# A change to a kernel

A Trainium2 kernel in Tile for eight cores. Each change is traced through the code before it is run; then its result is given, and at the end why.

## The inputs

From the reference program:

~~~python
kernel_name = 'mk_adaln_ffn_d1_seqx_r4_6d815f'
~~~

The reference program's inputs, by name, type and shape, before any split over the cores:

~~~text
x: bfloat16 [64, 64, 256]
cond_512: bfloat16 [64, 128]
L0_cond_down_project: bfloat16 [256, 64]
L0_cond_down_gamma: bfloat16 [128, 64]
L0_cond_down_beta: bfloat16 [128, 64]
L0_cond_up_project: bfloat16 [64, 256]
L0_cond_up_gamma: bfloat16 [128, 256]
L0_cond_up_beta: bfloat16 [128, 256]
L0_ffn_attn_norm_w: bfloat16 [256]
L0_ffn_ffn_norm_w: bfloat16 [256]
L0_ffn_qkv_w: bfloat16 [256, 1536]
L0_ffn_qkv_b: bfloat16 [1536]
L0_ffn_proj_w: bfloat16 [1024, 256]
L0_ffn_proj_b: bfloat16 [256]
L0_ffn_attn_sink: bfloat16 [16]
L0_ffn_gate_w: bfloat16 [256, 32]
L0_ffn_gate_b: bfloat16 [32]
L0_ffn_W_up: bfloat16 [32, 256, 512]
L0_ffn_W_down: bfloat16 [32, 256, 256]
~~~

## The kernel

This version passes the check below.

~~~python
import numpy as np
import concourse.bass as bass
from concourse import mybir
from concourse.libnrt import PhysicalAddress, get_dma_mask_from_physical, logical_to_physical_core_id
BF = mybir.dt.bfloat16
F16 = mybir.dt.float16
F32 = mybir.dt.float32
AF = mybir.ActivationFunctionType
ALU = mybir.AluOpType
AX = mybir.AxisListType
def input_shard_spec():
    ax = ("core_a", "core_b", "hbm")
    return {"x": (ax, None, None), "cond_512": (ax, None)}
def const_tables():
    pos = np.arange(64, dtype=np.float32) / 32.0
    inv = (1.0 / 150000.0 ** (np.arange(0, 64, 2, dtype=np.float32) / 64.0)).astype(np.float32)
    f = inv[:, None] * pos[None, :]
    cos = np.repeat(np.cos(f), 2, axis=0)
    sin = np.repeat(np.sin(f), 2, axis=0)
    cos = np.concatenate([cos, cos], 0)
    sin = np.concatenate([sin, sin], 0)
    rope = np.stack([cos, sin, cos / 8, sin / 8, sin / 8, -cos / 8], 1)
    ident = np.eye(128, dtype=np.float32)
    q = np.arange(128) % 64
    mask = np.where(np.arange(64)[None, :] > q[:, None], -1e30, 0.0).astype(np.float32)
    tri = (np.arange(128)[:, None] < np.arange(32)[None, :]).astype(np.float32)
    ev = np.arange(128, dtype=np.float32)[:, None]
    iota = np.broadcast_to(np.arange(128, dtype=np.float32)[None, :], (128, 128))
    return np.concatenate([ident, rope.reshape(128, 384), mask, tri, ev, iota], 1).astype(np.float32)
def bc(ap, axis, n):
    a = ap.unsqueeze(axis)
    shp = list(a.shape)
    shp[axis] = n
    return a.to_broadcast(shp)
def kernel(tc, ins, outs):
    nc = tc.nc
    E = 32
    x, cond = ins["x"], ins["cond_512"]
    L = {k[3:]: v for k, v in ins.items() if k.startswith("L0_")}
    import contextlib
    with contextlib.ExitStack() as st:
        wp = st.enter_context(tc.sbuf_pool(name="wp", bufs=1))
        bp = st.enter_context(tc.sbuf_pool(name="bp", bufs=1))
        sp = st.enter_context(tc.sbuf_pool(name="sp", bufs=2))
        pp = st.enter_context(tc.psum_pool(name="pp", bufs=3))
        cur = [0]
        nc.scalar.preload_act_table_set("natural_log_exp_and_others") if hasattr(nc.scalar, "preload_act_table_set") else nc.preload_act_table_set("natural_log_exp_and_others")
        def bank(dt=F32, shape=(128, 512), g=None):
            return pp.tile(list(shape), dt, name=f"bk{cur[0] if g is None else g}")
        def W(shape, dt, name):
            return wp.tile(list(shape), dt, name=name)
        ya = pp.tile([128, 4, 256], F32, name="ya", bufs=1)
        ones = W([128, 128], BF, "ones")
        nc.vector.memset(ones[:], 1.0)
        for _ in range(7):
            nc.tensor.matmul(ya[:, 0:2, :].rearrange("p i n -> p (i n)"), ones[:], bc(ones[:], 1, 4), start=True, stop=True, skip_group_check=True)
        x_sb = bp.tile([128, 4, 256], BF, name="x_sb")
        cond_sb = W([8, 128], BF, "cond_sb")
        ctab = W([128, 128], F32, "ctab")
        ctr = bp.tile([128, 609], F32, name="big")
        dgb = W([128, 2, 64], BF, "dgb")
        ugb = W([128, 2, 256], BF, "ugb")
        pd = W([128, 2, 64], BF, "pd")
        pu = W([128, 256], BF, "pu")
        wq = W([128, 2, 512], BF, "wq")
        wqs = bp.tile([128, 4096], BF, name="yT")
        wqv = wqs[:, 0:2048].rearrange("p (k n) -> p k n", k=2)
        qbv = W([1, 256], BF, "qbv")
        wo = W([128, 8, 256], BF, "wo")
        wg = W([128, 2, 32], BF, "wg")
        gb = W([1, 32], BF, "gb")
        wup = W([128, E, 2, 512], BF, "wup")
        wdn = W([128, E, 2, 256], BF, "wdn")
        tabs = nc.inline_tensor(const_tables(), name="ctabs")
        qkvb = L["ffn_qkv_b"]
        vr = W([24, 64], BF, "vr")
        nr = W([6, 128], BF, "nr")
        srow = W([1, 16], BF, "srow")
        nc.sync.dma_start(out=x_sb[:], in_=x[:, :, :].flatten().rearrange("(i p d) -> p i d", p=128, d=256))
        nc.scalar.dma_start(out=cond_sb[:], in_=cond[:, :])
        nc.sync.dma_start(out=ctab[:, 0:128], in_=tabs[:, 0:128])
        nc.sync.dma_start(out=ctr[:], in_=tabs[:, 128:737])
        nc.scalar.dma_start(out=dgb[:, 0, :], in_=L["cond_down_gamma"][:, :])
        nc.scalar.dma_start(out=dgb[:, 1, :], in_=L["cond_down_beta"][:, :])
        nc.scalar.dma_start(out=pd[:], in_=L["cond_down_project"][:, :].rearrange("(k p) h -> p k h", p=128))
        nc.sync.dma_start(out=ugb[:, 0, :], in_=L["cond_up_gamma"][:, :])
        nc.sync.dma_start(out=ugb[:, 1, :], in_=L["cond_up_beta"][:, :])
        nc.sync.dma_start(out=pu[0:64, :], in_=L["cond_up_project"][:, :])
        nc.sync.dma_start(out=pu[64:128, :], in_=L["cond_up_project"][:, :])
        nc.sync.dma_start(out=wqv, in_=L["ffn_qkv_w"][:, 0:1024].rearrange("(k p) n -> p k n", p=128))
        nc.sync.dma_start(out=wq[:], in_=L["ffn_qkv_w"][:, 1024:1536].rearrange("(k p) n -> p k n", p=128))
        nc.gpsimd.dma_start(out=nr[0:2, :], in_=L["ffn_attn_norm_w"][:].rearrange("(k p) -> k p", p=128))
        nc.gpsimd.dma_start(out=nr[2:4, :], in_=L["ffn_ffn_norm_w"][:].rearrange("(k p) -> k p", p=128))
        nc.gpsimd.dma_start(out=nr[4:6, :], in_=L["ffn_proj_b"][:].rearrange("(k p) -> k p", p=128))
        nc.gpsimd.dma_start(out=vr[:], in_=qkvb[:].rearrange("(r d) -> r d", d=64))
        nc.gpsimd.dma_start(out=srow[:], in_=L["ffn_attn_sink"][:].unsqueeze(0))
        nc.gpsimd.dma_start(out=qbv[:], in_=qkvb[1280:1536].unsqueeze(0))
        nc.gpsimd.dma_start(out=gb[:], in_=L["ffn_gate_b"][:].unsqueeze(0))
        wov = L["ffn_proj_w"][:, :].rearrange("(g h r d) n -> h d g r n", g=2, h=2, r=4)
        for hh in range(2):
            for g in range(2):
                nc.sync.dma_start(out=wo[hh * 64:hh * 64 + 64, g * 4:g * 4 + 4, :], in_=wov[hh][:, g])
        nc.sync.dma_start(out=wg[:], in_=L["ffn_gate_w"][:, :].rearrange("(k p) n -> p k n", p=128))
        for e in range(0, E, 4):
            nc.sync.dma_start(out=wup[:, e:e + 4].rearrange("p e k n -> p (e k) n"),
                              in_=L["ffn_W_up"][e:e + 4].rearrange("e (k p) n -> p (e k) n", p=128))
            nc.sync.dma_start(out=wdn[:, e:e + 4].rearrange("p e k n -> p (e k) n"),
                              in_=L["ffn_W_down"][e:e + 4].rearrange("e (k p) n -> p (e k) n", p=128))
        idb = W([128, 128], BF, "idb")
        idh = W([128, 128], F16, "idh")
        rope = W([128, 6, 64], F16, "rope")
        maskt = W([128, 64], BF, "maskt")
        nc.vector.tensor_copy(idb[:], ctab[:, 0:128])
        nc.gpsimd.tensor_copy(idh[:], ctab[:, 0:128])
        nc.gpsimd.tensor_copy(rope[:].rearrange("p a b -> p (a b)"), ctr[:, 0:384])
        nc.gpsimd.tensor_copy(maskt[:], ctr[:, 384:448])
        S0, S1, S2, N1, ST = 20, 17, 13, 76, 4
        SS = S1 + S2
        trib = W([32, 32], BF, "trib")
        nc.gpsimd.tensor_copy(trib[:], ctr[0:32, 448:480])
        iop = W([32, N1], F32, "iop")
        nc.gpsimd.tensor_scalar(iop[:], ctr[0:32, 481:481 + N1], 1.0, None, op0=ALU.add)
        evb = W([32, 1], BF, "evb")
        nc.gpsimd.tensor_copy(evb[:], ctr[0:32, 480:481])
        tvb = W([32, 4], BF, "tvb")
        for i in range(4):
            nc.gpsimd.memset(tvb[:, i:i + 1], float(i))
        onesf = W([128, 128], F32, "onesf")
        nc.vector.memset(onesf[:], 1.0)
        nhalf = W([128, 1], F32, "nhalf")
        nc.vector.memset(nhalf[:], -0.5)
        vrr = W([24, 64], BF, "vrr")
        v2_ = vr[:].rearrange("p (j t) -> p t j", t=2)
        r2_ = vrr[:].rearrange("p (j t) -> p t j", t=2)
        nc.gpsimd.tensor_scalar(r2_[:, 0], v2_[:, 1], -1.0, None, op0=ALU.mult)
        nc.gpsimd.tensor_copy(r2_[:, 1], v2_[:, 0])
        wkr = W([128, 2, 256], BF, "wkr")
        for k in range(2):
            src = wq[:, k, 0:256].rearrange("p (j t) -> p t j", t=2)
            dst = wkr[:, k, :].rearrange("p (j t) -> p t j", t=2)
            nc.gpsimd.tensor_scalar(dst[:, 0], src[:, 1], -1.0, None, op0=ALU.mult)
            nc.gpsimd.tensor_copy(dst[:, 1], src[:, 0])
        wqp = W([128, 2, 8, 128], BF, "wqp")
        condT = W([128, 8], BF, "condT")
        t = bank(BF, (128, 1024))
        nc.tensor.transpose(t[:, 0:8], cond_sb[:], idb[0:8, 0:8])
        nc.vector.tensor_copy(condT[:], t[:, 0:8])
        xT = W([128, 2, 512], BF, "xT")
        t = bank(BF, (128, 1024))
        for k in range(2):
            for i in range(4):
                nc.tensor.transpose(t[:, k * 512 + i * 128:k * 512 + i * 128 + 128], x_sb[:, i, k * 128:k * 128 + 128], idb[:])
        for k in range(2):
            nc.scalar.copy(xT[:, k, :], t[:, k * 512:k * 512 + 512])
        cdx = sp.tile([128, 8, 64], BF, name=f"ab{cur[0]}", bufs=2)
        nc.vector.tensor_copy(cdx[:], bc(condT[:], 2, 64))
        wd = sp.tile([128, 2, 8, 64], BF, name=f"pT{cur[0]}", bufs=1)
        dbb = sp.tile([128, 8, 64], BF, name=f"kt{cur[0]}", bufs=2)
        for hb in range(2):
            t = bank()
            t4 = t[:].rearrange("p (b two h) -> p b two h", b=4, two=2)
            for b in range(4):
                bb = hb * 4 + b
                nc.tensor.matmul(t[:, b * 128:b * 128 + 128], condT[:, bb:bb + 1].to_broadcast([128, 128]),
                                 dgb[:].rearrange("p a h -> p (a h)"), start=True, stop=True)
            nc.vector.tensor_tensor(wd[:, :, hb * 4:hb * 4 + 4, :], bc(pd[:], 2, 4), bc(t4[:, :, 0, :], 1, 2), op=ALU.mult)
            nc.scalar.copy(dbb[:, hb * 4:hb * 4 + 4, :], t4[:, :, 1, :])
        act = W([128, 4, 64], BF, "act")
        t = bank()
        for i in range(4):
            for par in range(2):
                b = 2 * i + par
                o = t[par * 64:par * 64 + 64, i * 64:i * 64 + 64]
                for n, lhs in enumerate([wd[:, 0, b, :], wd[:, 1, b, :], dbb[:, b, :], dbb[:, b, :]]):
                    nc.tensor.matmul(o, lhs, xT[:, n % 2, b * 64:b * 64 + 64], start=(n == 0), stop=(n == 3))
        nc.scalar.activation(act[:].rearrange("p i t -> p (i t)"), t[:, 0:256], AF.Relu)
        h0 = bp.tile([128, 2, 512], F32, name="h0")
        wu = sp.tile([128, 4, 256], BF, name="p20", bufs=1)
        ubb = sp.tile([128, 4, 256], BF, name="p21", bufs=1)
        for i in range(4):
            t = bank()
            nc.tensor.matmul(t[:], cdx[:, 2 * i:2 * i + 2, :].rearrange("p a h -> p (a h)"),
                             ugb[:].rearrange("p a h -> p (a h)"), start=True, stop=True)
            nc.vector.tensor_tensor(wu[:, i, :], pu[:], t[:, 0:256], op=ALU.mult)
            nc.scalar.copy(ubb[:, i, :], t[:, 256:512])
        for par in range(2):
            t = bank()
            t4 = t[:].rearrange("p (d i q) -> p d i q", d=2, i=4)
            ph = slice(par * 64, par * 64 + 64)
            for d in range(2):
                nc.tensor.matmul(t4[:, d], idb[:], xT[:, d, :].rearrange("p (i a q) -> p a i q", a=2, q=64)[:, par],
                                 start=(d == 0), stop=False, skip_group_check=True)
            for d in range(2):
                for i in range(4):
                    for lhs in (wu, ubb):
                        nc.tensor.matmul(t4[:, d, i, :], lhs[ph, i, d * 128:d * 128 + 128],
                                         act[ph, i, :], start=False, stop=True, skip_group_check=True)
            for d in range(2):
                o = h0[:, d, :].rearrange("p (i a q) -> p a i q", a=2, q=64)[:, par]
                if par == 0:
                    nc.scalar.copy(o, t4[:, d])
                else:
                    nc.vector.tensor_copy(o, t4[:, d])
        vec = W([128, 26], F32, "vec")
        t = bank(BF, (128, 1024))
        for hh in range(2):
            nc.tensor.transpose(t[hh * 64:hh * 64 + 64, 0:24], vr[:], idb[0:24, 0:24])
            nc.tensor.transpose(t[hh * 64:hh * 64 + 64, 24:48], vrr[:], idb[0:24, 0:24])
        nc.tensor.transpose(t[:, 48:54], nr[:], idb[0:6, 0:6])
        t2 = bank()
        for hh in range(2):
            nc.tensor.matmul(t2[hh * 64:hh * 64 + 64, 0:16], ones[0:1, 0:64], srow[:], start=True, stop=True)
        nc.tensor.matmul(t2[:, 16:48], ones[0:1, :], gb[:], start=True, stop=True)
        for hh in range(2):
            hs = slice(hh * 64, hh * 64 + 64)
            nc.vector.tensor_copy(vec[hs, 0:8].rearrange("p (g r) -> p g r", g=2),
                                  t[hs, 0:16].rearrange("p (g h r) -> p h g r", g=2, h=2)[:, hh])
            nc.vector.tensor_copy(vec[hs, 8:10], t[hs, 16 + hh:20:2])
            nc.vector.tensor_copy(vec[hs, 10:12], t[hs, 40 + hh:44:2])
            nc.vector.tensor_copy(vec[hs, 18:26].rearrange("p (g r) -> p g r", g=2),
                                  t2[hs, 0:16].rearrange("p (g h r) -> p h g r", g=2, h=2)[:, hh])
        nc.vector.tensor_copy(vec[:, 12:18], t[:, 48:54])
        gbb = W([128, 32], F32, "gbb")
        nc.vector.tensor_copy(gbb[:], t2[:, 16:48])
        qbf = vec[:, 0:8]
        kbf = [vec[:, 8:10], vec[:, 10:12]]
        nwf = vec[:, 12:16].rearrange("p (a k) -> p a k", a=2)
        pbf = vec[:, 16:18]
        sinkf = vec[:, 18:26]
        for k in range(2):
            for g in range(2):
                nc.vector.tensor_copy(wqp[:, k, g * 4:g * 4 + 4, :].rearrange("p r (h d) -> p r h d", h=2),
                                      wqv[:, k, g * 512:g * 512 + 512].rearrange("p (h r d) -> p r h d", h=2, r=4))
        wgs = W([128, 2, 32], F32, "wgs")
        for k in range(2):
            nc.gpsimd.tensor_scalar(wgs[:, k, :], wg[:, k, :], nwf[:, 1, k:k + 1], None, op0=ALU.mult)
        epsc = W([128, 1], F32, "epsc")
        nc.gpsimd.memset(epsc[:], 1e-5)
        rst = {}
        rtok = {}
        def rms_a(src, g, fast=True, tok=False, mid=None):
            cur[0] = g
            ts = slice(g * 256, g * 256 + 256)
            sq = sp.tile([128, 2, 256], BF, name=f"sq{g}", bufs=1)
            if False:
                nc.scalar.activation(sq[:], src[:, :, ts], AF.Square, scale=1.0 / 16)
            else:
                for k in range(2):
                    nc.scalar.activation(sq[:, k, :], src[:, k, ts], AF.Square, scale=1.0 / 16)
            t = bank()
            if fast:
                if tok:
                    for j in range(2):
                        for k in range(2):
                            nc.tensor.matmul(t[:, 256 + j:257 + j], sq[:, k, j * 128:j * 128 + 128], ones[:, 0:1], start=(k == 0), stop=(k == 1))
                    rs = rtok[g] = sp.tile([128, 2], F32, name=f"rs{g}", bufs=1)
                    nc.scalar.activation(rs[:], t[:, 256:258], AF.Ln, bias=epsc[:])
                    nc.scalar.activation(rs[:], rs[:], AF.Exp, scale=-0.5)
                    if mid:
                        mid()
                for k in range(2):
                    nc.tensor.matmul(t[:, 0:256], ones[:], sq[:, k, :], start=(k == 0), stop=(k == 1))
                rb = sp.tile([128, 256], F32, name=f"dg{g}", bufs=1)
                nc.scalar.activation(rb[:], t[:, 0:256], AF.Ln, bias=epsc[:])
                nc.scalar.activation(rb[:], rb[:], AF.Exp, scale=-0.5)
                rst[g] = rb
                return
            for j in range(2):
                for k in range(2):
                    nc.tensor.matmul(t[:, 256 + j:257 + j], sq[:, k, j * 128:j * 128 + 128], ones[:, 0:1], start=(k == 0), stop=(k == 1))
            rs = sp.tile([128, 2], F32, name=f"rs{g}", bufs=1)
            nc.vector.tensor_scalar(rs[:], t[:, 256:258], 1e-5, None, op0=ALU.add)
            nc.gpsimd.tensor_tensor(rs[:], rs[:], nhalf[:].to_broadcast([128, 2]), op=ALU.pow)
            rst[g] = rtok[g] = rs
        def rms_b(src, out, wsel, g, fast=True, eng=None, part=None):
            cur[0] = g
            ts = slice(g * 256, g * 256 + 256)
            if fast or part == 1:
                rb = rst[g]
            else:
                dg = sp.tile([128, 256], F32, name=f"dg{g}", bufs=1)
                for j in range(2):
                    nc.vector.tensor_scalar(dg[:, j * 128:j * 128 + 128], ctab[:, 0:128], rst[g][:, j:j + 1], None, op0=ALU.mult)
                rb = bank()
                for j in range(2):
                    nc.tensor.matmul(rb[:, j * 128:j * 128 + 128], onesf[:], dg[:, j * 128:j * 128 + 128], start=True, stop=True)
                rst[g] = rb
            if part == 0:
                return
            if eng is not None:
                for k in range(2):
                    eng.tensor_tensor(out[:, k, ts], xw[:, k, :], rb[:, 0:256], op=ALU.mult)
                return
            for k in range(2):
                nc.vector.scalar_tensor_tensor(out[:, k, ts], src[:, k, ts], nwf[:, wsel, k:k + 1], rb[:, 0:256], op0=ALU.mult, op1=ALU.mult)
        hT = bp.tile([128, 2, 512], F16, name="hT")
        h2 = bp.tile([128, 2, 512], F16, name="h2")
        v_sb = W([128, 4, 256], F16, "v_sb")
        kr = W([128, 2, 2, 512], F16, "kr")
        qr = bp.tile([128, 8, 2, 512], F16, name="big")
        yT = bp.tile([128, 4096], F16, name="yT")[:].rearrange("p (c t) -> p c t", c=8)
        x2 = h0
        kst, qst = {}, {}
        def k_mm(g, gp):
            cur[0] = g
            ts = slice(g * 256, g * 256 + 256)
            ab = sp.tile([128, 2, 256], F16, name=f"ab{g}", bufs=2)
            t = bank()
            for w in range(2):
                for k in range(2):
                    lhs = wq[:, k, gp * 128:gp * 128 + 128] if w == 0 else wkr[:, k, gp * 128:gp * 128 + 128]
                    nc.tensor.matmul(t[:, w * 256:w * 256 + 256], lhs, hT[:, k, ts], start=(k == 0), stop=(k == 1))
            for w in range(2):
                nc.scalar.activation(ab[:, w, :], t[:, w * 256:w * 256 + 256], AF.Identity, bias=kbf[w][:, gp:gp + 1])
            kst[g, gp] = ab
        def k_rope(g, gp):
            ts = slice(g * 256, g * 256 + 256)
            ab = kst[g, gp]
            for s in range(2):
                tt = sp.tile([128, 2, 256], F16, name=f"kt{g}", bufs=2)
                nc.vector.tensor_tensor(tt[:].rearrange("p w (b t) -> p w b t", b=4), ab[:].rearrange("p w (b t) -> p w b t", b=4),
                                        bc(rope[:, 2 + 2 * s:4 + 2 * s, :], 2, 4), op=ALU.mult)
                nc.vector.tensor_tensor(kr[:, gp, s, ts], tt[:, 0, :], tt[:, 1, :], op=ALU.add)
        def q_mm(g, c0):
            cur[0] = g
            ts = slice(g * 256, g * 256 + 256)
            t = bank()
            qa = qst[g, c0] = sp.tile([128, 2, 256], F16, name=f"qa{g}", bufs=2 + 2 * g)
            for c in (c0, c0 + 1):
                for k in range(2):
                    nc.tensor.matmul(t[:, (c - c0) * 256:(c - c0) * 256 + 256], wqp[:, k, c, :], hT[:, k, ts], start=(k == 0), stop=(k == 1))
            for c in (c0, c0 + 1):
                nc.scalar.activation(qa[:, c - c0, :], t[:, (c - c0) * 256:(c - c0) * 256 + 256], AF.Identity, bias=qbf[:, c:c + 1])
        def q_rope(g, c0):
            ts = slice(g * 256, g * 256 + 256)
            qa = qst[g, c0]
            for c in (c0, c0 + 1):
                nc.vector.tensor_tensor(qr[:, c, :, ts].rearrange("p s (b t) -> p s b t", b=4),
                                        bc(qa[:, c - c0, :].rearrange("p (b t) -> p b t", b=4), 1, 2),
                                        bc(rope[:, 0:2, :], 2, 4), op=ALU.mult)
        def vpart(g):
            cur[0] = g
            t = bank()
            for i in (2 * g, 2 * g + 1):
                o = t[:, (i % 2) * 256:(i % 2) * 256 + 256]
                for k in range(2):
                    nc.tensor.matmul(o, hT[:, k, i * 128:i * 128 + 128], wq[:, k, 256:512], start=(k == 0), stop=False)
                nc.tensor.matmul(o, ones[0:1, :], qbv[:], start=False, stop=True)
            nc.scalar.copy(v_sb[:, 2 * g:2 * g + 2, :], t[:].rearrange("p (i n) -> p i n", i=2))
        p2s = {}
        sst = {}
        def qk(b):
            cur[0] = b // 4
            if b % 2 == 0:
                p2s[b // 2] = sp.tile([128, 8, 2, 64], F16, name=f"p2{cur[0]}", bufs=1)
            S = bank(F32, (128, 8, 64))
            nc.tensor.matmul(S[:].rearrange("p c k -> p (c k)"), idb[:], bc(maskt[:], 1, 8), start=True, stop=False, skip_group_check=True)
            for c in range(8):
                for s in range(2):
                    for hh in range(2):
                        hs = slice(hh * 64, hh * 64 + 64)
                        nc.tensor.matmul(S[hs, c, :], qr[hs, c, s, b * 64:b * 64 + 64], kr[hs, c // 4, s, b * 64:b * 64 + 64],
                                         start=False, stop=True, skip_group_check=True)
            sst[b] = dict(S=S)
        def smax(*bs):
            for b in bs:
                cur[0] = b // 4
                mx = sst[b]["mx"] = sp.tile([128, 8], F32, name=f"mx{cur[0]}", bufs=3)
                nc.vector.tensor_reduce(mx[:], sst[b]["S"][:], axis=AX.X, op=ALU.max)
            for b in bs:
                cur[0] = b // 4
                mx = sst[b]["mx"]
                nc.vector.tensor_tensor(mx[:], mx[:], sinkf, op=ALU.max)
                es = sst[b]["es"] = sp.tile([128, 8], F32, name=f"es{cur[0]}", bufs=3)
                nc.gpsimd.tensor_tensor(es[:], sinkf, mx[:], op=ALU.subtract)
        def sexp(*bs):
            for b in bs:
                cur[0] = b // 4
                mx = sst[b]["mx"]
                dd = sp.tile([128, 512], F32, name=f"dd{cur[0]}", bufs=2)
                nc.vector.tensor_tensor(dd[:].rearrange("p (c k) -> p c k", c=8), sst[b]["S"][:], bc(mx[:], 2, 64), op=ALU.subtract)
                es = sst[b]["es"]
                pe = sst[b]["pe"] = sp.tile([128, 8, 64], F16, name=f"pe{cur[0]}", bufs=3 - cur[0])
                nc.scalar.activation(pe[:].rearrange("p c k -> p (c k)"), dd[:], AF.Exp)
                nc.scalar.activation(es[:], es[:], AF.Exp)
        def snorm(*bs, split=False):
            sms = []
            for b in bs:
                cur[0] = b // 4
                sm = sp.tile([128, 8], F32, name=f"sm{cur[0]}", bufs=2)
                nc.vector.tensor_reduce(sm[:], sst[b]["pe"][:], axis=AX.X, op=ALU.add)
                sms.append(sm)
            for b, sm in zip(bs, sms):
                nc.vector.tensor_tensor(sm[:], sm[:], sst[b]["es"][:], op=ALU.add)
            for b, sm in zip(bs, sms):
                nc.vector.reciprocal(sm[:], sm[:])
            for b, sm in zip(bs, sms):
                eng = nc.vector if split and b % 2 else nc.gpsimd
                eng.tensor_tensor(p2s[b // 2][:, :, b % 2, :], sst[b]["pe"][:], bc(sm[:], 2, 64), op=ALU.mult)
        pTs = {}
        def turnp(i):
            cur[0] = i // 2
            p2 = p2s[i]
            pT = pTs[i] = sp.tile([128, 8, 128], F16, name=f"pT{cur[0]}", bufs=1)
            t = bank(F16, (128, 1024))
            ts = (t, bank(F16, (128, 1024)) if i == 1 else t)
            for c in range(8):
                nc.tensor.transpose(ts[c // 4][:, c * 128:c * 128 + 128], p2[:, c].rearrange("p a k -> p (a k)"), idh[:])
            for gp in range(2):
                t = ts[gp]
                cp = nc.vector.tensor_copy if gp and i == 1 else nc.scalar.copy
                cp(pT[:, gp * 4:gp * 4 + 4].rearrange("p c t -> p (c t)"), t[:, gp * 512:gp * 512 + 512])
        def attend(i):
            cur[0] = i // 2
            pT = pTs[i]
            for par in range(2):
                yp = bank()
                y4 = yp[:].rearrange("p (g r q) -> p g r q", g=2, r=4)
                ps = slice(par * 64, par * 64 + 64)
                for gp in range(2):
                    for hh in range(2):
                        nc.tensor.matmul(y4[hh * 64:hh * 64 + 64, gp], v_sb[ps, i, (2 * gp + hh) * 64:(2 * gp + hh) * 64 + 64],
                                         pT[ps, gp * 4:gp * 4 + 4, hh * 64:hh * 64 + 64], start=True, stop=True, skip_group_check=True)
                b = 2 * i + par
                cp = nc.vector.tensor_copy if par and i == 1 else nc.scalar.copy
                cp(yT[:, :, b * 64:b * 64 + 64], yp[:].rearrange("p (c q) -> p c q", c=8))
        msk = W([128, 4, 32], BF, "msk")
        cw = W([128, 4, 32], BF, "cw")
        cT = W([32, 512], BF, "cT")
        acb = W([32, 4], BF, "acb")
        slot = W([32, 6], F32, "slot")
        sel0 = W([32, 2, S0], BF, "sel0")
        sel1 = W([32, 4, N1], BF, "sel1")
        CF = S0 + SS
        csel = W([128, CF + N1], F32, "csel")
        L1 = 2 * S0
        LF = L1 + 2 * SS
        LN = LF + 2 * N1
        lst = W([1, LN + 8], mybir.dt.int32, "lst")
        pst = {}
        def proj_mm(i, ds=(0, 1)):
            g = i // 2
            cur[0] = g
            if g not in pst:
                pst[g] = bank()
            t = pst[g]
            for d in ds:
                o = t[:, d * 256 + (i % 2) * 128:d * 256 + (i % 2) * 128 + 128]
                for c in range(8):
                    nc.tensor.matmul(o, wo[:, c, d * 128:d * 128 + 128], yT[:, c, i * 128:i * 128 + 128], start=(c == 0), stop=(c == 7))
        def proj_x2(g):
            ts = slice(g * 256, g * 256 + 256)
            t = pst[g]
            for d in range(2):
                nc.vector.scalar_tensor_tensor(x2[:, d, ts], t[:, d * 256:d * 256 + 256], pbf[:, d:d + 1], h0[:, d, ts], op0=ALU.add, op1=ALU.add)
        def residual(g):
            for i in (2 * g, 2 * g + 1):
                for d in range(2):
                    o = ya[:, i, d * 128:d * 128 + 128]
                    nc.tensor.matmul(o, x2[:, d, i * 128:i * 128 + 128], ctab[:, 0:128], start=(i % 2 == 0 and d == 0), stop=True, skip_group_check=True)
                    nc.tensor.matmul(o, xT[:, d, i * 128:i * 128 + 128], idb[:], start=False, stop=True, skip_group_check=True)
        gst = {}
        def gate_raw(g, js=(0, 1)):
            cur[0] = g
            if ("raw", g) not in gst:
                gst["raw", g] = bank()
            lg = gst["raw", g]
            for i in (2 * g + j for j in js):
                o = lg[:, (i % 2) * 32:(i % 2) * 32 + 32]
                for k in range(2):
                    nc.tensor.matmul(o, x2[:, k, i * 128:i * 128 + 128], wgs[:, k, :], start=(k == 0), stop=(k == 1))
        def gate_a(g, fill=None):
            cur[0] = g
            lg = gst["raw", g]
            lgs = sp.tile([128, 2, 32], F32, name=f"lgs{g}", bufs=1)
            m8 = sp.tile([128, 2, 8], F32, name=f"m8{g}", bufs=1)
            for j in range(2):
                nc.vector.scalar_tensor_tensor(lgs[:, j, :], lg[:, j * 32:j * 32 + 32], rtok[g][:, j:j + 1], gbb[:], op0=ALU.mult, op1=ALU.add)
            gi = slice(2 * g, 2 * g + 2)
            for j in range(2):
                nc.vector.max(m8[:, j, :], lgs[:, j, :])
            nc.vector.tensor_tensor(msk[:, gi, :], lgs[:], bc(m8[:, :, 3], 2, 32), op=ALU.is_ge)
            t = bank()
            for j in range(2):
                nc.tensor.matmul(t[0:32, j:j + 1], msk[:, 2 * g + j, :], ones[:, 0:1], start=True, stop=True)
            if fill:
                fill[0]()
            nc.vector.tensor_scalar(acb[:, gi], t[0:32, 0:2], 0.5, None, op0=ALU.is_ge)
            gd = sp.tile([128, 2, 32], F32, name=f"gd{g}", bufs=1)
            nc.vector.tensor_tensor(gd[:], lgs[:], bc(m8[:, :, 0], 2, 32), op=ALU.subtract)
            nc.scalar.activation(gd[:], gd[:], AF.Exp)
            gst[g] = gd
            if fill:
                fill[1]()
        def gate_b(g, fill=None):
            cur[0] = g
            gi = slice(2 * g, 2 * g + 2)
            rk = bank()
            a0, a1 = acb[:, 2 * g:2 * g + 1], acb[:, 2 * g + 1:2 * g + 2]
            nc.tensor.matmul(rk[0:32, 0:2], trib[:], acb[:, gi], start=True, stop=g == 1, skip_group_check=True)
            if g == 0:
                nc.tensor.matmul(rk[0:32, 1:2], ones[0:32, 0:32], a0, start=False, stop=True, skip_group_check=True)
                nc.tensor.matmul(rk[0:32, 2:3], ones[0:32, 0:32], a0, start=False, stop=True, skip_group_check=True)
                nc.tensor.matmul(rk[0:32, 2:3], ones[0:32, 0:32], a1, start=False, stop=True, skip_group_check=True)
                nc.vector.scalar_tensor_tensor(slot[:, 4:6], rk[0:32, 0:2], 1.0, acb[:, gi], op0=ALU.add, op1=ALU.mult)
                nc.vector.tensor_tensor(sel0[:], bc(iop[:, 0:S0], 1, 2), bc(slot[:, 4:6], 2, S0), op=ALU.is_equal)
                if fill:
                    fill()
                lists(sel0, [0, 1], 0, 0, S0)
                nc.vector.tensor_scalar(ov[:], rk[0:32, 2:3], -float(S0), 0.0, op0=ALU.add, op1=ALU.max)
                nc.gpsimd.tensor_scalar(slot[:, 0:2], slot[:, 4:6], -float(S0), None, op0=ALU.add)
                nc.gpsimd.tensor_scalar(ov[:], ov[:], 1.0, None, op0=ALU.add)
            else:
                nc.vector.scalar_tensor_tensor(slot[:, 2:3], rk[0:32, 0:1], ov[:], acb[:, 2:3], op0=ALU.add, op1=ALU.mult)
                nc.vector.scalar_tensor_tensor(slot[:, 3:4], rk[0:32, 1:2], 1.0, acb[:, 3:4], op0=ALU.add, op1=ALU.mult)
                nc.vector.tensor_tensor(sel1[:, 0:3, 0:S1], bc(iop[:, 0:S1], 1, 3), bc(slot[:, 0:3], 2, S1), op=ALU.is_equal)
                nc.vector.tensor_tensor(sel1[:, 3, 0:S2], iop[:, 0:S2], slot[:, 3:4].to_broadcast([32, S2]), op=ALU.is_equal)
                if fill:
                    fill()
                lists(sel1, range(3), L1, 0, S1, S2)
        def gate_c0(g):
            if ("gs", g) in gst:
                return
            gd = gst[g]
            nc.vector.tensor_tensor(gd[:], gd[:], msk[:, 2 * g:2 * g + 2, :], op=ALU.mult)
            gs = gst["gs", g] = sp.tile([128, 2], F32, name=f"gs{g}", bufs=1)
            nc.vector.tensor_reduce(gs[:], gd[:], axis=AX.X, op=ALU.add)
        def gate_c(g):
            cur[0] = g
            gi = slice(2 * g, 2 * g + 2)
            gd = gst[g]
            gate_c0(g)
            gs = gst["gs", g]
            nc.vector.reciprocal(gs[:], gs[:])
            nc.vector.tensor_tensor(cw[:, gi, :], gd[:], bc(gs[:], 2, 32), op=ALU.mult)
            t = bank(BF, (128, 1024))
            for j in range(2):
                nc.tensor.transpose(t[0:32, j * 128:j * 128 + 128], cw[:, 2 * g + j, :], idb[:])
            nc.vector.tensor_copy(cT[:, g * 256:g * 256 + 256], t[0:32, 0:256])
        def gate_d(g):
            cur[0] = g
            if g == 0:
                weights(sel0, [0, 1], 0, 0, S0)
            else:
                weights(sel1, range(3), S0, 0, S1, S2)
        ov = W([32, 1], F32, "ov")
        def lists(sel, tiles, base, lo, hi, more=0):
            m = hi - lo
            n = m + more
            t = bank()
            for q in range(2):
                for j, i in enumerate(tiles):
                    nc.tensor.matmul(t[0:1, q * n:q * n + m], evb[:] if q == 0 else tvb[:, i:i + 1], sel[:, i, lo:hi],
                                     start=(j == 0), stop=(j == len(tiles) - 1))
                if more:
                    nc.tensor.matmul(t[0:1, q * n + m:q * n + n], evb[:] if q == 0 else tvb[:, 3:4], sel[:, 3, 0:more], start=True, stop=True)
            nc.vector.tensor_copy(lst[:, base + 2 * lo:base + 2 * (lo + n)].rearrange("p (s q) -> p q s", q=2),
                                  t[0:1, 0:2 * n].rearrange("p (q s) -> p q s", q=2))
        def weights(sel, tiles, base, lo, hi, more=0):
            m = hi - lo
            n = m + more
            t = bank()
            for j, i in enumerate(tiles):
                nc.tensor.matmul(t[:, 0:m], cT[:, i * 128:i * 128 + 128], sel[:, i, lo:hi], start=(j == 0), stop=(j == len(tiles) - 1))
            if more:
                nc.tensor.matmul(t[:, m:n], cT[:, 384:512], sel[:, 3, 0:more], start=True, stop=True)
            if lo:
                nc.vector.tensor_copy(csel[:, base + lo:base + lo + n], t[:, 0:n])
            else:
                h = hi if base == 0 else ST
                nc.vector.tensor_scalar(csel[:, base:base + h], t[:, 0:h], 0.5, None, op0=ALU.mult)
                if h < n:
                    nc.vector.tensor_copy(csel[:, base + h:base + n], t[:, h:n])
        wupf = wup[:].rearrange("p e k n -> p e (k n)")
        wdnf = wdn[:].rearrange("p e k n -> p e (k n)")
        PE = mybir.EngineType.PE
        def mg():
            st_["r"] += 1
            return 0 if st_["s"] < S0 + 2 else st_["r"] % 2
        def up_mm(ve, vt):
            ug = bank(g=mg())
            for k in range(2):
                nc.tensor.matmul(ug[:], h2[:, k, bass.ds(vt * 128, 128)], wupf[:, bass.ds(ve, 1), k * 512:k * 512 + 512].rearrange("p a n -> p (a n)"),
                                 start=(k == 0), stop=(k == 1))
            return ug
        def up(ve, vt, ccol, use_tanh, ug=None):
            if ug is None:
                ug = up_mm(ve, vt)
            if use_tanh:
                tu = sp.tile([128, 512], F32, name="dd0", bufs=2)
                nc.scalar.activation(tu[:, 0:256], ug[:, 256:512], AF.Tanh, scale=0.5)
                if use_tanh == 1:
                    nc.scalar.activation(tu[:, 256:512], ug[:, 0:256], AF.Copy, scale=ccol)
                return ug, tu
            sg = sp.tile([128, 256], BF, name="sg", bufs=2)
            nc.scalar.activation(sg[:], ug[:, 256:512], AF.Silu)
            return ug, sg
        def mix(ug, sg, ccol, use_tanh):
            hm = sp.tile([128, 256], BF, name="hm", bufs=3)
            if use_tanh:
                nc.vector.scalar_tensor_tensor(sg[:, 0:256], sg[:, 0:256], 1.0, ug[:, 256:512], op0=ALU.add, op1=ALU.mult)
                if use_tanh == 1:
                    nc.gpsimd.tensor_tensor(hm[:], sg[:, 0:256], sg[:, 256:512], op=ALU.mult)
                else:
                    nc.vector.scalar_tensor_tensor(hm[:], ug[:, 0:256], ccol, sg[:, 0:256], op0=ALU.mult, op1=ALU.mult)
            else:
                nc.vector.scalar_tensor_tensor(hm[:], ug[:, 0:256], ccol, sg[:], op0=ALU.mult, op1=ALU.mult)
            return hm
        def turn(hm):
            tp = bank(BF, (128, 1024), g=mg())
            for f in range(2):
                nc.tensor.transpose(tp[:, f * 128:f * 128 + 128], hm[:, f * 128:f * 128 + 128], idb[:])
            hT_ = sp.tile([128, 256], BF, name="hmT", bufs=3)
            nc.scalar.copy(hT_[:], tp[:, 0:256])
            return hT_
        def down(ve, vt, hT_):
            for f in range(2):
                nc.tensor.matmul(ya[:, bass.ds(vt, 1), :].rearrange("p a n -> p (a n)"), hT_[:, f * 128:f * 128 + 128],
                                 wdnf[:, bass.ds(ve, 1), f * 256:f * 256 + 256].rearrange("p a n -> p (a n)"),
                                 start=False, stop=True, skip_group_check=True)
        def load(a, n):
            v = nc.values_load_multi_w_load_instructions(lst[0:1, a:a + 2 * n] if isinstance(a, int) else lst[0:1, bass.ds(a, 2 * n)], engines=(PE,), min_val=0, max_val=E - 1,
                                                         skip_runtime_bounds_check_because="an index by construction")[1]
            return [(v[2 * j], nc.s_assert_within(v[2 * j + 1], 0, 3, skip_runtime_bounds_check_because="an index by construction")) for j in range(n)]
        st_ = dict(vals=[], ug={}, hm={}, ht={}, s=0, r=0, pre={})
        NT = S0 + SS
        def form(j):
            return 0 if j >= S0 + ST else 1 if j < 9 else 2
        def moe(n):
            for _ in range(n):
                s = st_["s"]
                vals, ug, hm, ht = st_["vals"], st_["ug"], st_["hm"], st_["ht"]
                if s < S0 and s % 5 == 0 and s:
                    vals += load(2 * s, 5)
                elif S0 <= s < NT and (s - S0) % 6 == 0:
                    vals += load(L1 + 2 * (s - S0), 6)
                dp = lambda j: 3 if form(j) else 2
                for j in sorted(hm):
                    if j + dp(j) <= s:
                        ht[j] = turn(hm.pop(j))
                if s == S0 + ST:
                    nc.scalar.preload_act_table_set("silu_and_others") if hasattr(nc.scalar, "preload_act_table_set") else nc.preload_act_table_set("silu_and_others")
                if s < NT:
                    ug[s] = up(*vals[s], csel[:, s:s + 1], form(s), st_["pre"].pop(s, None))
                if 1 <= s < NT + 1:
                    hm[s - 1] = mix(*ug.pop(s - 1), csel[:, s - 1:s], form(s - 1))
                for j in sorted(ht):
                    if j + dp(j) + 1 <= s:
                        down(*vals[j], ht.pop(j))
                st_["s"] += 1
        def warm(n):
            for _ in range(n):
                nc.tensor.matmul(ya[:, 0:2, :].rearrange("p i n -> p (i n)"), idb[:], bc(idb[:], 1, 4), start=True, stop=True, skip_group_check=True)
        def fill(n):
            t = bank(g=1)
            for _ in range(n):
                nc.tensor.matmul(t[:], idb[:], bc(idb[:], 1, 4), start=True, stop=True, skip_group_check=True)
        order = st.enter_context(contextlib.ExitStack())
        order.enter_context(tc.manual_schedule())
        rms_a(h0, 0)
        warm(2)
        rms_b(h0, hT, 0, 0)
        k_mm(0, 0)
        q_mm(0, 0)
        k_mm(0, 1)
        q_mm(0, 2)
        k_rope(0, 0)
        q_rope(0, 0)
        rms_a(h0, 1)
        k_rope(0, 1)
        q_rope(0, 2)
        q_mm(0, 4)
        q_mm(0, 6)
        rms_b(h0, hT, 0, 1)
        q_rope(0, 4)
        q_rope(0, 6)
        vpart(0)
        warm(2)
        qk(0)
        qk(1)
        k_mm(1, 0)
        k_mm(1, 1)
        smax(0, 1)
        sexp(0, 1)
        qk(2)
        q_mm(1, 0)
        qk(3)
        smax(2, 3)
        q_mm(1, 2)
        q_mm(1, 4)
        snorm(0, 1)
        q_mm(1, 6)
        vpart(1)
        sexp(2, 3)
        warm(5)
        snorm(2, 3, split=True)
        turnp(0)
        k_rope(1, 0)
        warm(4)
        attend(0)
        warm(1)
        turnp(1)
        k_rope(1, 1)
        proj_mm(0, (0,))
        attend(1)
        q_rope(1, 0)
        q_rope(1, 2)
        proj_mm(0, (1,))
        proj_mm(1)
        proj_x2(0)
        gate_raw(0, (0,))
        xw = sp.tile([128, 2, 256], F32, name="pT0", bufs=1)
        for k in range(2):
            nc.gpsimd.tensor_scalar(xw[:, k, :], x2[:, k, 0:256], nwf[:, 1, k:k + 1], None, op0=ALU.mult)
        rms_a(x2, 0, tok=True, mid=lambda: gate_raw(0, (1,)))
        q_rope(1, 4)
        warm(3)
        gate_a(0)
        nc.scalar.preload_act_table_set("exp_and_others") if hasattr(nc.scalar, "preload_act_table_set") else nc.preload_act_table_set("exp_and_others")
        rms_b(x2, h2, 1, 0, eng=nc.gpsimd)
        gate_b(0, lambda: (warm(1), gate_c0(0)))
        warm(1)
        st_["vals"] += load(0, 1)
        st_["pre"][0] = up_mm(*st_["vals"][0])
        gate_c(0)
        st_["vals"] += load(2, 4)
        q_rope(1, 6)
        qk(4)
        gate_d(0)
        smax(4)
        moe(1)
        qk(5)
        sexp(4)
        moe(1)
        smax(5)
        qk(6)
        sexp(5)
        residual(0)
        moe(1)
        smax(6)
        snorm(4, 5, split=True)
        moe(1)
        qk(7)
        sexp(6)
        moe(1)
        smax(7)
        turnp(2)
        moe(1)
        sexp(7)
        attend(2)
        moe(1)
        snorm(6, 7, split=True)
        moe(1)
        proj_mm(2)
        moe(1)
        turnp(3)
        moe(1)
        attend(3)
        moe(2)
        proj_mm(3)
        proj_x2(1)
        gate_raw(1)
        rms_a(x2, 1, False)
        residual(1)
        moe(1)
        gate_a(1, (lambda: rms_b(x2, h2, 1, 1, False, part=0), lambda: rms_b(x2, h2, 1, 1, False, part=1)))
        fill(2)
        moe(1)
        gate_b(1, lambda: gate_c0(1))
        fill(1)
        moe(1)
        fill(1)
        gate_c(1)
        moe(1)
        gate_d(1)
        every = bp.tile([128, 7 * 1024], BF, name="big")
        parts = (every[:, 0:7 * 768].rearrange("p (r i d) -> p r i d", r=7, i=3), every[:, 7 * 768:7 * 1024].rearrange("p (r i d) -> p r i d", r=7, i=1))
        ob = bp.tile([128, 4, 256], BF, name="x_sb")
        out_v = outs[0][:, :, :].flatten().rearrange("(r i p d) -> p r i d", r=8, i=4, p=128)
        cc = st.enter_context(tc.collective(replica_groups=[list(range(8))], shared_outs=[every[:]], sems=2))
        def send(c, tiles):
            n = len(tiles)
            t0 = tiles[0]
            for arm in tc.SwitchCoreId([mybir.EngineType.Pool, mybir.EngineType.SP], n=128):
                r = arm.logical % 8
                root = arm.logical - r
                def phys(q):
                    return logical_to_physical_core_id(root + q, arm.node_id_4)
                def mask(q):
                    return get_dma_mask_from_physical(phys(q), phys(0))
                if r:
                    pa = PhysicalAddress.from_phys(phys(0), node_id=arm.node_id_4)
                    cc.remote_dma(parts[c][:, r - 1].rearrange("p i d -> p (i d)"), ob[:, t0:t0 + n, :].rearrange("p i d -> p (i d)"),
                                  remote_sem=cc.sems[c], pid=pa.pnc, routing_id=pa.rid, dma_engine_mask=mask(r))
                else:
                    if c == 0:
                        cc.wait_entry_barrier(synchronizes=[every[:]])
                    cc.wait_inc(cc.sems[c], sum(bin(mask(q)).count("1") for q in range(1, 8)), acquire=[parts[c]])
                    nc.sync.dma_start(out=out_v[:, 0, t0:t0 + n], in_=ob[:, t0:t0 + n, :])
                    for i in range(n):
                        nc.sync.dma_start(out=out_v[:, 1:8, t0 + i], in_=parts[c][:, :, i])
        def rest(count, first, tiles, cap):
            with tc.If(count > first):
                k = len(tiles)
                a = tiles[0]
                nc.vector.tensor_tensor(sel1[:, a:a + k, first:cap], bc(iop[:, first:cap], 1, k), bc(slot[:, a:a + k], 2, cap - first), op=ALU.is_equal)
                lists(sel1, tiles, LF, first, cap)
                weights(sel1, tiles, CF, first, cap)
                with tc.For_i(first, count, 1) as s:
                    ve, vt = load(s * 2 + LF, 1)[0]
                    c1 = csel[:, bass.ds(s + CF, 1)]
                    down(ve, vt, turn(mix(*up(ve, vt, c1, False), c1, False)))
        moe(2)
        t = bank()
        for i in range(3):
            nc.tensor.matmul(t[0:1, 0:1], acb[:, i:i + 1], ones[0:32, 0:1], start=(i == 0), stop=(i == 2))
        nc.tensor.matmul(t[0:1, 1:2], acb[:, 3:4], ones[0:32, 0:1], start=True, stop=True)
        nc.vector.tensor_scalar(lst[:, LN:LN + 1], t[0:1, 0:1], -float(S0), 0.0, op0=ALU.add, op1=ALU.max)
        nc.vector.tensor_copy(lst[:, LN + 1:LN + 2], t[0:1, 1:2])
        moe(1)
        n012, n3 = (nc.values_load(lst[0:1, LN + j:LN + j + 1], min_val=0, max_val=m, skip_runtime_bounds_check_because="a count of flags") for j, m in ((0, N1), (1, 32)))
        moe(S0 + S1 + 3 - st_["s"])
        rest(n012, S1, [0, 1, 2], N1)
        nc.vector.tensor_copy(ob[:, 0, :], ya[:, 0, :])
        moe(1)
        nc.vector.tensor_copy(ob[:, 1, :], ya[:, 1, :])
        moe(1)
        nc.vector.tensor_copy(ob[:, 2, :], ya[:, 2, :])
        send(0, [0, 1, 2])
        moe(NT + 3 - st_["s"])
        rest(n3, S2, [3], 32)
        nc.vector.tensor_copy(ob[:, 3, 0:128], ya[:, 3, 0:128])
        nc.scalar.copy(ob[:, 3, 128:256], ya[:, 3, 128:256])
        send(1, [3])
        order.close()
~~~

## The check

Each version is built for the chip and then run in the instruction-level simulator with its race detector on. The run must end, and the outputs must be finite and agree with the reference within bounds. A version can fail by a data race, a semaphore race, a deadlock, NaN or inf, wrong values, a read of memory that it has not written, or a refusal by the build. The simulator fills memory that was never written with NaN and refuses most reads of bytes that still belong to an earlier tile. Tile gives a tile its slot at its first write; tiles of one tag take their slots in the order in which the code first writes them, while other ready work may be reordered; a deadlock over slots is found when the kernel is built. The race detector takes semaphore waits and drains, with what follows from them, as order. Queue order serves between TensorE's matmuls and transposes, except in the row-tile case below; on another engine it does not order a compute instruction's write after an earlier compute instruction's read, whatever the distance. It also counts as data races, when nothing orders them, two engines on one PSUM bank and 32-partition quadrant, reads included; two matmuls from different row tiles of one tiling mode into one bank and quadrant; and two Pool instructions in which different Q7 cores both read or both write the same 16 partitions, the cores being counted from each operand's start partition. A wait on an engine's compute instruction covers its earlier compute instructions. Most reads of SBUF or PSUM bytes last written under another tensor's name are refused, padding included.

## Change 1, to the kernel above

~~~diff
--- before.py
+++ after.py
@@ -576,7 +576,7 @@
         PE = mybir.EngineType.PE
         def mg():
             st_["r"] += 1
-            return 0 if st_["s"] < S0 + 2 else st_["r"] % 2
+            return st_["r"] % 2 if "both" in st_ else 0
         def up_mm(ve, vt):
             ug = bank(g=mg())
             for k in range(2):
@@ -773,6 +773,7 @@
         gate_c(1)
         moe(1)
         gate_d(1)
+        st_["both"] = True
         every = bp.tile([128, 7 * 1024], BF, name="big")
         parts = (every[:, 0:7 * 768].rearrange("p (r i d) -> p r i d", r=7, i=3), every[:, 7 * 768:7 * 1024].rearrange("p (r i d) -> p r i d", r=7, i=1))
         ob = bp.tile([128, 4, 256], BF, name="x_sb")
@@ -810,14 +811,14 @@
                     ve, vt = load(s * 2 + LF, 1)[0]
                     c1 = csel[:, bass.ds(s + CF, 1)]
                     down(ve, vt, turn(mix(*up(ve, vt, c1, False), c1, False)))
-        moe(2)
+        moe(S0 + 1 - st_["s"])
         t = bank()
         for i in range(3):
             nc.tensor.matmul(t[0:1, 0:1], acb[:, i:i + 1], ones[0:32, 0:1], start=(i == 0), stop=(i == 2))
         nc.tensor.matmul(t[0:1, 1:2], acb[:, 3:4], ones[0:32, 0:1], start=True, stop=True)
         nc.vector.tensor_scalar(lst[:, LN:LN + 1], t[0:1, 0:1], -float(S0), 0.0, op0=ALU.add, op1=ALU.max)
         nc.vector.tensor_copy(lst[:, LN + 1:LN + 2], t[0:1, 1:2])
-        moe(1)
+        moe(3)
         n012, n3 = (nc.values_load(lst[0:1, LN + j:LN + j + 1], min_val=0, max_val=m, skip_runtime_bounds_check_because="a count of flags") for j, m in ((0, N1), (1, 32)))
         moe(S0 + S1 + 3 - st_["s"])
         rest(n012, S1, [0, 1, 2], N1)
~~~

### Trace

1. Hunks in order.
- `mg()` now returns `st_["r"] % 2` once the key `both` exists, else 0. This selects tag bk0 or bk1 for `up_mm` and `turn`.
- `st_["both"] = True` is set after `gate_d(1)`.
- `moe(2)` becomes `moe(S0 + 1 - st_["s"])`, and the next `moe(1)` becomes `moe(3)`. These move the counting matmuls (a bk1 bank, `lst[LN]`, `lst[LN+1]`) and the two `values_load` calls relative to the experts.

2. Value of `s` at the flag. The `moe` calls after `gate_d(0)` number ten single ones up to the one after `turnp(3)`, so s=10. `moe(2)` after `attend(3)` gives 12. The calls after `residual(1)`, after the first `fill(2)`, after `gate_b(1)` and after `gate_c(1)` give 13, 14, 15 and 16. The flag therefore comes up at s=16. The first changed call is moe(5), running s=16..20; moe(3) runs 21..23; then `S0 + S1 + 3 - st_["s"]` is 40-24=16, ending at s=40 as before. No count goes negative, and every expert index still runs once.

3. Which tag each tile gets. `r` is incremented on every `mg()` call in both versions. The preloaded up for s=0 takes r=1, and iteration 1's up takes 2. From s=2, iteration s turns j=s-2 at r=2s-1 and then ups at r=2s. At s=16 that is 31 (bk1) for `tp` and 32 (bk0) for `ug`; at s=20, 39 and 40; at s=21, 41 and 42. Before the change, s=16..21 took bk0 for both. From s=22 the choice is identical. At s=26 no turn is due, since `dp(24)` is 3, so the up takes r=51 (bk1); that was already so.

4. Could the earlier use of bk1 deadlock over its three slots? The bk1 tiles before s=16 come from `proj_mm`, `gate_raw(1)`, `rms_a`, `gate_a`, `rb`, `gate_b`, `lists`, `fill`, `gate_c` and `gate_d(1)`.
Their last readers are all written earlier: `proj_x2(1)` reads `pst[1]`, `gate_a(1)` reads the raw logits, rms part 1 inside `gate_a` reads `rb`, and `weights` copies its own `t` into `csel`. `fill` tiles have no reader. None is held open past `gate_d(1)`.

5. Middle trip, s=18, slots by hand. `turn(16)` writes `tp` in bk1, read at once by `nc.scalar.copy(hT_[:], tp[:, 0:256])`. `up(18)` writes `ug` in bk0, while `ug[17]` is still open in bk0 until `mix` in this trip. That is two live bk0 tiles against three slots. A fourth allocation waits only on readers already written. At s=16, bk0 still holds `ug[15]`; its mix is in the same trip, after one allocation. No cycle forms.

6. Does the count tile `t = bank()` collide? `cur[0]` is 1 after `gate_d(1)`, so it takes bk1. At that point `ug[20]` is open in bk0 and the bk1 `tp` tiles have their copies written. Live tiles never share a bank, and Tile orders slot reuse, so no bank conflict with ScalarE or VectorE follows. Its second group's `start=True` clears flags over the bank, but the first group is complete, and the Trainium skill's PSUM page says only bits are cleared, not data.

7. Does the load at s=20 now read early? `load(L1 + 0, 6)` reads `lst[40:52]`. `lists(sel1, range(3), L1, 0, S1, S2)` in `gate_b(1)` wrote 40..99. `csel[:, 20:21]` comes from `gate_d(1)`, which writes columns 20..49. `h2` for group 1 was produced in `gate_a(1)`. All precede s=16.

8. Does the moved count read have its writer? `lst[:, LN:LN + 1]` and `LN + 1` are written by VectorE before `moe(3)`; `n012, n3` load afterwards, and `rest(n012, ...)` is later still. `acb` is complete from both `gate_a` calls. The s=20 expert load now precedes the lasting count registers, so n012 and n3 are held alongside fewer other values; the load at s=26 meets them as before. The `silu` preload at s=24 still follows both loads.

9. Could `rest` see a different tag? Its `up` and `turn` call `mg()` with `both` set and the same `r`, so they give the tags of the passing code. `"both" in st_` is a plain dictionary test; no code iterates `st_`.

10. Weighing: no place fails. The riskiest new access is `tp` at s=16..21 in bk1 among the gate and count tiles; `nc.scalar.copy(hT_[:], tp[:, 0:256])`, immediately after the transposes, closes each one. The forecast is a pass.

Verdict before the run: it passes the check (chance of passing: 93 in 100).

### Result

The version passed the check.

## Why change 1 passed

A near version deadlocked:

~~~text
concourse.bass_interp.DeadlockException: Deadlock detected!
Tile bk1_2096 (needed by I-2094, BassTileConditionalBlock from kernel.py::807) is waiting for a slot of tag 'bk1' (without tag= or offset=, a tile's tag is its name) of pool 'pp' (bufs=3); only 1 of that tag's slots is held (by bk1_2085), but this control-flow block can't start until as many are free as its body uses.
If the tiles on a line above must be live at the same time, raise bufs= for their tag or give some of them another tag.
Core 0, ins I-2140, InstTensorCopy from kernel.py::828 deadlocked waiting for instruction I-2139, InstMatmult from kernel.py::622 to complete in instruction I-2140
[cut]
~~~

From that version to this one:

~~~diff
--- before.py
+++ after.py
@@ -575,11 +575,7 @@
         wdnf = wdn[:].rearrange("p e k n -> p e (k n)")
         PE = mybir.EngineType.PE
-        def mg(k=0):
-            if st_["s"] < 12:
-                return 0
-            if st_["s"] < S0 + 2:
-                return k
+        def mg():
             st_["r"] += 1
-            return st_["r"] % 2
+            return st_["r"] % 2 if "both" in st_ else 0
         def up_mm(ve, vt):
             ug = bank(g=mg())
@@ -612,5 +608,5 @@
             return hm
         def turn(hm):
-            tp = bank(BF, (128, 1024), g=mg(1))
+            tp = bank(BF, (128, 1024), g=mg())
             for f in range(2):
                 nc.tensor.transpose(tp[:, f * 128:f * 128 + 128], hm[:, f * 128:f * 128 + 128], idb[:])
@@ -778,4 +774,5 @@
         moe(1)
         gate_d(1)
+        st_["both"] = True
         every = bp.tile([128, 7 * 1024], BF, name="big")
         parts = (every[:, 0:7 * 768].rearrange("p (r i d) -> p r i d", r=7, i=3), every[:, 7 * 768:7 * 1024].rearrange("p (r i d) -> p r i d", r=7, i=1))
~~~

The riskiest place is `with tc.If(count > first):` in the first `rest`. Its body takes three bk1 tiles: one each in `lists` and `weights`, whose `bank()` uses `cur[0]` = 1, and one of the two from `up_mm` and `turn`, which alternate. With bufs=3, every bk1 slot must be free before the block starts. `moe` stops at s=40 with `ug[39]` open, since its `mix` comes in the `moe(1)` after the block.

So `ug[39]` must lie in bk0. `st_["r"] += 1` on every `mg()` call, from the first up, keeps it there. `dp` is 3 for the tanh forms and 2 for silu, so from s=2 the up at s takes r=2s-1 through s=25. At s=26 turns 23 and 24 both fall due (r=50, 51) and the up takes 52. From there it takes 2s, giving 78 at s=39: even, bk0.

The near version returned before counting while s<22. Its up at s=22 takes r=2, at s=26 takes 11, and at s=39 takes 37: bk1. No other bk1 tile has a reader written after the block, so it is the message's bk1_2085, the one slot held while the conditional block wanted all three. The rule is in the message: this control-flow block can't start until as many `bk1` slots are free as its body uses.

On a chip. No chip run of this version is shown, and a pass in the simulator leaves that open.

The trace in hindsight. The forecast was right. Step 9, with step 3's "From s=22 the choice is identical", came nearest: the tags around `rest` stay those of the passing code. But no step weighed the open `ug[39]` against the block's three bk1 tiles.

False: step 3, "turns j=s-2 at r=2s-1 and then ups at r=2s": j=s-3 at 2s-2, up 2s-1, so s=16 gives 30 (bk0) and 31 (bk1). "no turn is due ... r=51 (bk1)": two are due, and the up takes 52 (bk0). Step 5, "`turn(16)` writes `tp` in bk1", "`up(18)` writes `ug` in bk0": turn(15) in bk0, up(18) in bk1; `ug[17]` is in bk1. Step 6, "`ug[20]` is open in bk0": r=39, bk1. Step 10, "`tp` at s=16..21 in bk1": the ups are there. Step 3's "at s=20, 39 and 40; at s=21, 41 and 42" should be 38 and 39, then 40 and 41. Step 5's "two live bk0 tiles" are two live bk1 tiles. Step 4's list of the bk1 tiles before s=16 leaves out those of `k_mm`, `q_mm`, `vpart`, `qk`, `turnp` and `attend` for group 1; their readers too are written before `gate_d(1)`, so its conclusion stands.

To carry over. When a change alters when a tag-alternating counter advances, recount its parity up to each control-flow block and check that tiles left open there that the block does not use, like `ug[39]` here, leave as many slots of each alternated tag as the block's body uses.
